# A change to a kernel

A Trainium2 kernel in Tile for eight cores. Each change is traced through the code before it is run; then its result is given, and at the end why.

## The inputs

From the reference program:

~~~python
kernel_name = 'mk_conv_preact_d1_conv_nchw128_15c5c1'
_drawn_inputs = setup_float32
def setup_float32(seed: int = 0):
    np.random.seed(seed)
    _w = jnp.asarray
    def _rec_inputs():
        import jax
        import jax.numpy as jnp
        _gk = jax.random.key(0)
        x = -9.26e-05 + 0.9999 * jax.random.normal(jax.random.fold_in(_gk, 1), (128, 128, 48, 48), jnp.float32)
        return x
    x = _rec_inputs()
    def _L0_conv_setup():
        import jax, jax.numpy as jnp
        import numpy as np
        B, H, W = (128, 48, 48)
        CEN_IN, CEN_OUT, DIR_IN, DIR_OUT, CEN_K, DIR_K = (32, 32, 24, 24, 3, 5)
        C_IN = CEN_IN + 4 * DIR_IN
        def _dwconv(x, k):
            C = x.shape[1]
            return jax.lax.conv_general_dilated(x, k[:, None], window_strides=(1, 1), padding='SAME', dimension_numbers=('NCHW', 'OIHW', 'NCHW'), feature_group_count=C)
        key = jax.random.key(0)
        ks = jax.random.split(key, 8)
        s = 0.1
        return {'x': jax.random.normal(ks[0], (B, C_IN, H, W), dtype=jnp.float32), 'cen_tensor': jax.random.normal(ks[1], (CEN_IN, CEN_K, CEN_K), dtype=jnp.float32) * s, 'dir_tensor': jax.random.normal(ks[2], (DIR_IN, DIR_K), dtype=jnp.float32) * s, 'cen2cen': jax.random.normal(ks[3], (CEN_OUT, CEN_IN), dtype=jnp.float32) * s, 'par2cen': jax.random.normal(ks[4], (CEN_OUT, DIR_IN), dtype=jnp.float32) * s, 'dia2cen': jax.random.normal(ks[5], (CEN_OUT, DIR_IN), dtype=jnp.float32) * s, 'cen2dir': jax.random.normal(ks[6], (DIR_OUT, CEN_IN), dtype=jnp.float32) * s, 'dir2dir': jax.random.normal(ks[7], (DIR_OUT, DIR_IN), dtype=jnp.float32) * s}
    _L0_conv_all = _L0_conv_setup()
    _L0_conv_in = {k: v for k, v in _L0_conv_all.items() if k in ('cen_tensor', 'dir_tensor', 'cen2cen', 'par2cen', 'dia2cen', 'cen2dir', 'dir2dir', )}
    del _L0_conv_all
    return {
        "x": x,
        "L0_conv_cen_tensor": _L0_conv_in["cen_tensor"],
        "L0_conv_dir_tensor": _L0_conv_in["dir_tensor"],
        "L0_conv_cen2cen": _L0_conv_in["cen2cen"],
        "L0_conv_par2cen": _L0_conv_in["par2cen"],
        "L0_conv_dia2cen": _L0_conv_in["dia2cen"],
        "L0_conv_cen2dir": _L0_conv_in["cen2dir"],
        "L0_conv_dir2dir": _L0_conv_in["dir2dir"],
    }
def setup_float32(seed=0):
    import zlib
    import numpy as np
    out = dict(_drawn_inputs(seed))
    spreads = {}
    factors = {}
    for name, (base, spread) in spreads.items():
        noise = np.random.default_rng([zlib.crc32(name.encode()), seed]).standard_normal(out[name].shape)
        drawn = base * np.exp(spread * noise) if base else spread * noise
        out[name] = jnp.asarray(drawn.astype(out[name].dtype))
    for name, factor in factors.items():
        out[name] = (out[name] * factor).astype(out[name].dtype)
    return out
def setup_inputs():
    return {k: jnp.asarray(v).astype(jnp.bfloat16) for k, v in setup_float32(0).items()}
~~~

## The kernel

This version passes the check below.

~~~python
import numpy as np
from concourse import mybir
import concourse.bass as bass
from concourse.expressions import smin, smax
from concourse.libnrt import PhysicalAddress, logical_to_physical_core_id, get_dma_mask_from_physical
bf = mybir.dt.bfloat16
f32 = mybir.dt.float32
ET = mybir.EngineType
AF = mybir.ActivationFunctionType
OP = mybir.AluOpType
HW = 2304
NSLOT = 22
OWN = 3
NBUF = 4
STAG = 3
RING = 3
R1_SLOTS = (0, 1, 2, 3, 4, 6, 8, 10, 12, 14, 16)
ALL_FAR = (0, 4, 5, 6)
def active_sets():
    sets, k = [], 0
    for s in range(NSLOT):
        cores = [0] if s < OWN else []
        cores += [1] if s in R1_SLOTS else []
        cores += [2, 3]
        skip = None
        if s not in ALL_FAR:
            skip = 4 + k % 4
            k += 1
        sets.append(cores + [c for c in (4, 5, 6, 7) if c != skip])
    return sets
ACTIVE = active_sets()
FIRST_IMG = [1 + sum(len(a) for a in ACTIVE[:s]) for s in range(NSLOT + 1)]
assert FIRST_IMG[-1] == 129
def input_shard_spec():
    return {}
def taps():
    c = [(dy, dx) for dy in (-1, 0, 1) for dx in (-1, 0, 1)]
    c.sort(key=lambda t: t != (0, 0))
    lst = [(0, (t[0] + 1) * 3 + t[1] + 1, t[0], t[1]) for t in c]
    dirs = {2: lambda k: (0, k - 2), 3: lambda k: (k - 2, 0), 4: lambda k: (k - 2, k - 2), 1: lambda k: (k - 2, 2 - k)}
    for seg in (2, 3, 4, 1):
        for k in (0, 1, 3, 4, 2):
            lst.append((seg, k) + dirs[seg](k))
    return lst
TAPS = taps()
NT = len(TAPS)
PER = 2 * NT
SEG_C0 = (0, 96, 32, 56, 80)
def image_of(s, core):
    return (FIRST_IMG[s] + ACTIVE[s].index(core)) % 128
def entries(s):
    return [c for c in ACTIVE[s] if c > 0]
def local(ch):
    return ch if ch < 32 else ch - 96 if ch >= 104 else (ch - 32) % 24
def seg_of(ch):
    return 0 if ch < 32 else (2, 3, 4, 1)[(ch - 32) // 24]
def kernel(tc, ins, outs):
    nc = tc.nc
    x = ins["x"]
    out = outs[0]
    ov = out.rearrange("b c h w -> b c (h w)")
    W = {k.replace("L0_conv_", ""): v for k, v in ins.items()}
    pid = nc.sync.partition_id()
    e = np.zeros((32, 8, 128), np.float32)
    for k in range(32):
        e[k, 0, k] = 1
    for j in range(4):
        for k in range(24):
            e[k, 1, 32 + 24 * j + k] = 1
            e[k, 2 + j, 32 + 24 * j + k] = 1
    for q in range(4):
        for k in range(32):
            e[k, 6, 32 * q + k] = 1
            if k < 24:
                e[k, 7, 32 * q + 8 + k] = 1
    consts = nc.inline_tensor(e.astype(mybir.dt.np(bf)))
    fc = np.zeros((128, 128 + 10 + 5), np.float32)
    for ch in range(128):
        for m in range(128):
            if local(ch) // 4 == (m % 32) // 4:
                fc[ch, m] = 0.25
        fc[ch, 128 + 2 * seg_of(ch): 130 + 2 * seg_of(ch)] = 1.0
    for p in range(128):
        l = p % 32
        for s in range(5):
            pad = (s == 1 and l < 8) or (s >= 2 and l >= 24)
            fc[p, 138 + s] = 1.0 if pad else 1e-5
    fcd = nc.inline_tensor(fc)
    with tc.sbuf_pool(name="one", bufs=1) as one, tc.sbuf_pool(name="op", bufs=5) as opool, \
            tc.sbuf_pool(name="sm", bufs=3) as sm, tc.sbuf_pool(name="rv", bufs=1) as rvp, \
            tc.psum_pool(name="cv", bufs=7) as cvp, tc.psum_pool(name="sp", bufs=1) as spp:
        cst = one.tile([32, 8, 128], bf, name="cst")
        fct = one.tile([128, 143], f32, name="fct")
        z = one.tile([32, 7, 4, 32], bf, name="z")
        zt = one.tile([32, 14], bf, name="zt")
        tapv = one.tile([128, 19], f32, name="tapv")
        at = [one.tile([128, 128], bf, name=f"at{s}") for s in range(5)]
        wt = [one.tile([128, 128], bf, name=f"wt{t}") for t in range(NT)]
        raws = [one.tile([128, 5, 16, 48], bf, name=f"raw{k}") for k in range(NBUF)]
        ress = [one.tile([128, HW], bf, name=f"res{k}") for k in range(NBUF)]
        dummy = one.tile([128, 1], f32, name="dummy")
        def load_from(i, b, img):
            raw, res = raws[i % NBUF], ress[i % NBUF]
            if i == 0:
                for h in range(2):
                    src = bass.AP(b.tensor, b.offset + 1152 * h, [[HW, 128], [1, 1152]])
                    nc.sync.dma_start(out=res[:, 1152 * h:1152 * h + 1152], in_=src)
            else:
                nc.sync.dma_start(out=res[:], in_=b.rearrange("b c h w -> (b c) (h w)"))
            if img not in (0, 127):
                for s in (0, 2, 3, 4, 1):
                    src = bass.AP(b.tensor, b.offset + (SEG_C0[s] * HW - 96), [[576, 4], [HW, 32], [1, 768]])
                    dst = raw[:, s].rearrange("p a b -> p (a b)")
                    nc.sync.dma_start(out=dst, in_=src)
                return
            for s0, ns, c0, cs in ((0, 2, 0, 96), (2, 3, 32, 24)):
                for q in range(4):
                    r0, r1 = max(12 * q - 2, 0), min(12 * q + 14, 48)
                    l0 = r0 - (12 * q - 2)
                    n = (r1 - r0) * 48
                    src = bass.AP(b.tensor, b.offset + (c0 * HW + r0 * 48), [[HW, 32], [cs * HW, ns], [1, n]])
                    dst = raw[32 * q:32 * q + 32, s0:s0 + ns, l0:l0 + r1 - r0, :].rearrange("p s a b -> p s (a b)")
                    nc.sync.dma_start(out=dst, in_=src)
        def load(i):
            idx = pid + FIRST_IMG[i]
            for c in range(8):
                if c not in ACTIVE[i]:
                    idx = idx - smin(smax(pid - c, 0), 1)
            load_from(i, x[bass.ds(idx, 1)], None)
        bns = {}
        def bn(i, k):
            if k == 0:
                bns[i] = sm.tile([128, 6, 6], f32, name="bn")
            nc.vector.bn_stats(out=bns[i][:, k], in_=ress[i % NBUF][:, 384 * k:384 * k + 384])
        def aggr(i):
            mv = sm.tile([128, 2], f32, name="mv")
            st = sm.tile([128, 5, 2], f32, name="st")
            nc.vector.bn_aggr(out=mv[:], in_=bns.pop(i)[:].rearrange("p a b -> p (a b)"))
            nc.vector.scalar_tensor_tensor(out=mv[:, 1:2], in0=mv[:, 0:1], scalar=mv[:, 0:1], in1=mv[:, 1:2], op0=OP.mult, op1=OP.add)
            nc.vector.tensor_tensor(out=st[:], in0=fct[:, 128:138].rearrange("p (a b) -> p a b", b=2),
                                    in1=mv[:].unsqueeze(1).broadcast_to([128, 5, 2]), op=OP.mult)
            return st
        def stats_mm(st):
            sp = spp.tile([128, 5, 2], f32, name="sp")
            nc.tensor.matmul(sp[:].rearrange("p a b -> p (a b)"), fct[:, 0:128], st[:].rearrange("p a b -> p (a b)"), start=True, stop=True)
            return sp
        def post1(sp):
            m2 = sm.tile([128, 5], f32, name="m2")
            sd = sm.tile([128, 5], f32, name="sd")
            mean = sm.tile([128, 5], f32, name="mean")
            nc.vector.tensor_copy(out=mean[:], in_=sp[:, :, 0])
            nc.vector.scalar_tensor_tensor(out=m2[:], in0=mean[:], scalar=-1.0, in1=mean[:], op0=OP.mult, op1=OP.mult)
            nc.vector.tensor_tensor(out=m2[:], in0=sp[:, :, 1], in1=m2[:], op=OP.add)
            nc.vector.scalar_tensor_tensor(out=m2[:], in0=m2[:], scalar=0.0, in1=fct[:, 138:143], op0=OP.max, op1=OP.add)
            nc.scalar.sqrt(out=sd[:], in_=m2[:])
            return mean, sd
        def post2(i, mean, sd, order):
            raw = raws[i % NBUF]
            rs = sm.tile([128, 5], f32, name="rs")
            nbias = sm.tile([128, 5], f32, name="nbias")
            nc.vector.reciprocal(out=rs[:], in_=sd[:])
            nc.vector.scalar_tensor_tensor(out=nbias[:], in0=mean[:], scalar=-1.0, in1=rs[:], op0=OP.mult, op1=OP.mult)
            for s, eng in order:
                v = raw[:, s].rearrange("p a b -> p (a b)")
                if eng == "v":
                    nc.vector.tensor_scalar(out=v, in0=v, scalar1=rs[:, s:s + 1], scalar2=nbias[:, s:s + 1], op0=OP.mult, op1=OP.add)
                else:
                    nc.scalar.activation(out=v, in_=v, func=AF.Identity, scale=rs[:, s:s + 1], bias=nbias[:, s:s + 1])
        def setup_dma():
            nc.vector.memset(z[:], 0.0)
            nc.vector.memset(zt[:], 0.0)
            nc.vector.memset(dummy[:], 1.0)
            nc.scalar.dma_start(out=zt[:, 0:9], in_=W["cen_tensor"].rearrange("c a b -> c (a b)"))
            nc.scalar.dma_start(out=zt[0:24, 9:14], in_=W["dir_tensor"][:])
            nc.gpsimd.dma_start(out=cst[:], in_=consts[:])
            for k, nm in enumerate(("cen2cen", "cen2dir", "par2cen", "dir2dir", "dia2cen")):
                o, n = W[nm].shape
                wb = W[nm][:]
                eng = nc.scalar if k < 2 else nc.gpsimd
                eng.dma_start(out=z[0:o, k, :, 0:n], in_=bass.AP(wb.tensor, wb.offset, [[n, o], [0, 4], [1, n]]))
            nc.gpsimd.dma_start(out=fct[:], in_=fcd[:])
            nc.scalar.sqrt(out=dummy[:], in_=dummy[:])
            nc.gpsimd.tensor_copy(out=z[:, 5, :, 8:32], in_=z[:, 3, :, 0:24])
            nc.gpsimd.tensor_copy(out=z[:, 6, :, 8:32], in_=z[:, 4, :, 0:24])
        def setup_w1():
            rep = lambda m: z[:, m].rearrange("p a b -> p (a b)")
            tp = spp.tile([128, 19], f32, name="sp")
            nc.tensor.matmul(tp[:, 0:14], cst[:, 6], zt[:], start=True, stop=True)
            nc.tensor.matmul(tp[:, 14:19], cst[:, 7], zt[:, 9:14], start=True, stop=True)
            nc.scalar.copy(out=tapv[:], in_=tp[:])
            comp = {0: ((0, 0), (1, 1)), 2: ((2, 0), (3, 2)), 3: ((2, 0), (3, 3)), 4: ((4, 0), (3, 4)), 1: ((6, 0), (5, 5))}
            for s in (0, 2, 3, 4, 1):
                ps = cvp.tile([128, 512], f32, name="cv")
                for n, (m, ei) in enumerate(comp[s]):
                    nc.tensor.matmul(ps[:, 0:128], rep(m), cst[:, ei], start=(n == 0), stop=(n == 1))
                nc.scalar.copy(out=at[s][:], in_=ps[:, 0:128])
                if s == 0:
                    tap_weights("a", range(0, 5))
        def tap_weights(eng, ts):
            for t in ts:
                s, k, dy, dx = TAPS[t]
                col = k if s == 0 else (14 + k if s == 1 else 9 + k)
                sc = tapv[:, col:col + 1]
                if eng == "a":
                    nc.scalar.activation(out=wt[t][:], in_=at[s][:], func=AF.Copy, scale=sc)
                else:
                    e = nc.vector if eng == "v" else nc.gpsimd
                    e.tensor_scalar(out=wt[t][:], in0=at[s][:], scalar1=sc, scalar2=None, op0=OP.mult)
        ps_of, o_of = {}, {}
        def step(q, g):
            i, r = divmod(g, PER)
            ch, t = divmod(r, NT)
            raw, res = raws[i % NBUF], ress[i % NBUF]
            if t == 0:
                ps_of[q] = cvp.tile([128, 512], f32, name="cv")
            ps = ps_of[q]
            s, k, dy, dx = TAPS[t]
            ra, rb = 12 * q + 6 * ch, 12 * q + 6 * ch + 6
            a = max(ra, -dy, 0) - ra
            b = min(rb, 48 - dy) - ra
            ca, cb = max(0, -dx), min(48, 48 - dx)
            pv = ps[:, 0:288].rearrange("p (a b) -> p a b", b=48)[:, a:b, ca:cb]
            l = 6 * ch + 2
            rv = raw[32 * q:32 * q + 32, s, l + a + dy:l + b + dy, ca + dx:cb + dx]
            nc.tensor.matmul(pv, wt[t][32 * q:32 * q + 32, :], rv, start=(t == 0), stop=(t == NT - 1))
            if t == NT - 1:
                sl = slice(ra * 48, rb * 48)
                if i == 0:
                    if (i, ch) not in o_of:
                        o_of[(i, ch)] = opool.tile([128, 4, 288], bf, name=f"oh{ch}", bufs=1)
                    ot = o_of[(i, ch)][:, q]
                else:
                    if i not in o_of:
                        o_of[i] = opool.tile([128, HW], bf, name="o")
                    ot = o_of[i][:, sl]
                nc.vector.tensor_tensor(out=ot, in0=ps[:, 0:288], in1=res[:, sl], op=OP.add)
        recv = rvp.tile([128, RING, 7, HW], bf, name="recv")
        def route(arm, core):
            d = logical_to_physical_core_id(arm.logical - arm.logical % 8 + core, 0)
            return dict(pid=PhysicalAddress.from_phys(d, 0).pnc, routing_id=arm.pa.rid,
                        dma_engine_mask=get_dma_mask_from_physical(arm.pa.phys, d))
        def runs(cores):
            out_runs = []
            for c in cores:
                if out_runs and out_runs[-1][-1] == c - 1:
                    out_runs[-1].append(c)
                else:
                    out_runs.append([c])
            return out_runs
        INC = lambda c: 16 if c < 4 else 8
        def exchange(cc, data, half1, credit, s, half=None, fetch=None):
            ents = entries(s)
            b = s % RING
            if half is not None:
                groups = [[c] for c in ents]
            elif s < OWN + 1:
                groups = [[c] for c in ents]
            else:
                groups = runs([c for c in ents if c < 4]) + runs([c for c in ents if c >= 4])
            w = slice(None) if half is None else slice(half * 1152, half * 1152 + 1152)
            for arm in tc.SwitchCoreId([ET.Pool, ET.SP], n=128):
                r = arm.logical % 8
                if fetch is not None and r in ACTIVE[fetch]:
                    img = image_of(fetch, r)
                    load_from(fetch, x[img:img + 1], img)
                if r == 0:
                    hv = lambda img: ov[img].rearrange("c (q k n) -> c k q n", q=4, k=2)[:, half]
                    if half is not None:
                        for q in range(4):
                            nc.sync.dma_start(out=hv(image_of(s, 0))[:, q], in_=o_of[(0, half)][:, q])
                    elif s < OWN:
                        nc.sync.dma_start(out=ov[image_of(s, 0)], in_=o_of[s][:])
                    cc.wait_entry_barrier(synchronizes=[])
                    for g in groups:
                        n = len(g)
                        for c in g:
                            sem = (half1 if half else data[b])[c - 1]
                            cc.wait_inc(sem, INC(c), acquire=[recv[:, b, c - 1, w]])
                        img = image_of(s, g[0])
                        if [image_of(s, c) for c in g] != list(range(img, img + n)):
                            for c in g:
                                nc.sync.dma_start(out=ov[image_of(s, c)], in_=recv[:, b, c - 1])
                        elif half is not None:
                            nc.sync.dma_start(out=hv(img), in_=recv[:, b, g[0] - 1, w].rearrange("p (q n) -> p q n", q=4))
                        else:
                            nc.sync.dma_start(out=ov[img:img + n].rearrange("b c f -> c b f"), in_=recv[:, b, g[0] - 1:g[0] - 1 + n])
                    if half != 0:
                        for c in ents:
                            if any(c in ACTIVE[s2] for s2 in range(s + RING, NSLOT, RING)):
                                cc.remote_sem_update(credit[b], **route(arm, c), release=[recv[:, b, c - 1]])
                elif r in ents:
                    if any(r in ACTIVE[s2] for s2 in range(s - RING, -1, -RING)):
                        cc.wait_inc(credit[b], INC(r), block_collective=True)
                    sem = (half1 if half else data[b])[r - 1]
                    src = o_of[s][:] if half is None else o_of[(0, half)][:].rearrange("p a b -> p (a b)")
                    cc.remote_dma(recv[:, b, r - 1, w], src, remote_sem=sem, **route(arm, 0))
                else:
                    cc.wait_entry_barrier(synchronizes=[])
        STEADY = ((0, "v"), (2, "a"), (3, "a"), (4, "a"), (1, "a"))
        FIRST = ((0, "v"), (2, "a"), (3, "v"), (4, "a"), (1, "v"))
        N = NSLOT
        with tc.manual_schedule(engines={ET.PE, ET.DVE, ET.Activation, ET.Pool}), \
                tc.collective(replica_groups=[list(range(8))], shared_outs=[recv[:]], sems=8 * RING + 7,
                              alternate_barrier_sems=True) as cc:
            sems = list(cc.sems)
            data = [sems[7 * b:7 * b + 7] for b in range(RING)]
            half1 = sems[7 * RING:7 * RING + 7]
            credit = sems[7 * RING + 7:]
            send = lambda s, half=None, fetch=None: exchange(cc, data, half1, credit, s, half, fetch if fetch is not None and fetch < N else None)
            setup_dma()
            load(0)
            load(1)
            load(2)
            setup_w1()
            for k in range(6):
                bn(0, k)
            st = aggr(0)
            tap_weights("p", range(19, NT))
            tap_weights("a", range(5, 9))
            tap_weights("v", range(9, 13))
            nc.gpsimd.memset(ress[3][:], 0.0)
            nc.gpsimd.memset(raws[3][:], 0.0)
            ms = post1(stats_mm(st))
            post2(0, *ms, FIRST)
            tap_weights("v", range(13, 19))
            BN_AT = (9, 12, 15, 18, 21, 24)
            for t in range(PER * N + 3 * STAG):
                i, r = divmod(t, PER)
                if i < N:
                    if i + 1 < N:
                        if r in BN_AT:
                            bn(i + 1, BN_AT.index(r))
                        if r == 27:
                            st = aggr(i + 1)
                        if r == 38:
                            ms = post1(stats_mm(st))
                        if r == 44:
                            post2(i + 1, *ms, STEADY)
                for q in range(4):
                    g = t - STAG * q
                    if 0 <= g < PER * N:
                        step(q, g)
                if t == NT + 3 * STAG:
                    send(0, 0, 3)
                if r == 10 and i >= 1:
                    send(i - 1, 1 if i == 1 else None, i + 3)
            send(N - 1)
~~~

## The check

Each version is built for the chip and then run in the instruction-level simulator with its race detector on. The run must end, and the outputs must be finite and agree with the reference within bounds. A version can fail by a data race, a semaphore race, a deadlock, NaN or inf, wrong values, a read of memory that it has not written, or a refusal by the build. The simulator fills memory that was never written with NaN and refuses most reads of bytes that still belong to an earlier tile. Tile gives a tile its slot at its first write; tiles of one tag take their slots in the order in which the code first writes them, while other ready work may be reordered; a deadlock over slots is found when the kernel is built.

## Change 1, to the kernel above

~~~diff
--- before.py
+++ after.py
@@ -99,19 +99,19 @@
         raws = [one.tile([128, 5, 16, 48], bf, name=f"raw{k}") for k in range(NBUF)]
         ress = [one.tile([128, HW], bf, name=f"res{k}") for k in range(NBUF)]
         dummy = one.tile([128, 1], f32, name="dummy")
-        def load_from(i, b, img):
+        def load_from(eng, i, b, img):
             raw, res = raws[i % NBUF], ress[i % NBUF]
             if i == 0:
                 for h in range(2):
                     src = bass.AP(b.tensor, b.offset + 1152 * h, [[HW, 128], [1, 1152]])
-                    nc.sync.dma_start(out=res[:, 1152 * h:1152 * h + 1152], in_=src)
+                    eng.dma_start(out=res[:, 1152 * h:1152 * h + 1152], in_=src)
             else:
-                nc.sync.dma_start(out=res[:], in_=b.rearrange("b c h w -> (b c) (h w)"))
+                eng.dma_start(out=res[:], in_=b.rearrange("b c h w -> (b c) (h w)"))
             if img not in (0, 127):
                 for s in (0, 2, 3, 4, 1):
                     src = bass.AP(b.tensor, b.offset + (SEG_C0[s] * HW - 96), [[576, 4], [HW, 32], [1, 768]])
                     dst = raw[:, s].rearrange("p a b -> p (a b)")
-                    nc.sync.dma_start(out=dst, in_=src)
+                    eng.dma_start(out=dst, in_=src)
                 return
             for s0, ns, c0, cs in ((0, 2, 0, 96), (2, 3, 32, 24)):
                 for q in range(4):
@@ -120,13 +120,13 @@
                     n = (r1 - r0) * 48
                     src = bass.AP(b.tensor, b.offset + (c0 * HW + r0 * 48), [[HW, 32], [cs * HW, ns], [1, n]])
                     dst = raw[32 * q:32 * q + 32, s0:s0 + ns, l0:l0 + r1 - r0, :].rearrange("p s a b -> p s (a b)")
-                    nc.sync.dma_start(out=dst, in_=src)
+                    eng.dma_start(out=dst, in_=src)
         def load(i):
             idx = pid + FIRST_IMG[i]
             for c in range(8):
                 if c not in ACTIVE[i]:
                     idx = idx - smin(smax(pid - c, 0), 1)
-            load_from(i, x[bass.ds(idx, 1)], None)
+            load_from(nc.sync, i, x[bass.ds(idx, 1)], None)
         bns = {}
         def bn(i, k):
             if k == 0:
@@ -248,6 +248,7 @@
                     out_runs.append([c])
             return out_runs
         INC = lambda c: 16 if c < 4 else 8
+        CREDIT = 2
         def exchange(cc, data, half1, credit, s, half=None, fetch=None):
             ents = entries(s)
             b = s % RING
@@ -262,7 +263,7 @@
                 r = arm.logical % 8
                 if fetch is not None and r in ACTIVE[fetch]:
                     img = image_of(fetch, r)
-                    load_from(fetch, x[img:img + 1], img)
+                    load_from(nc.gpsimd, fetch, x[img:img + 1], img)
                 if r == 0:
                     hv = lambda img: ov[img].rearrange("c (q k n) -> c k q n", q=4, k=2)[:, half]
                     if half is not None:
@@ -284,16 +285,16 @@
                             nc.sync.dma_start(out=hv(img), in_=recv[:, b, g[0] - 1, w].rearrange("p (q n) -> p q n", q=4))
                         else:
                             nc.sync.dma_start(out=ov[img:img + n].rearrange("b c f -> c b f"), in_=recv[:, b, g[0] - 1:g[0] - 1 + n])
-                    if half != 0:
-                        for c in ents:
-                            if any(c in ACTIVE[s2] for s2 in range(s + RING, NSLOT, RING)):
-                                cc.remote_sem_update(credit[b], **route(arm, c), release=[recv[:, b, c - 1]])
+                    if half != 0 and s + RING < NSLOT:
+                        cc.remote_sem_update_broadcast(credit[b], release=[recv[:, b]])
                 elif r in ents:
-                    if any(r in ACTIVE[s2] for s2 in range(s - RING, -1, -RING)):
-                        cc.wait_inc(credit[b], INC(r), block_collective=True)
+                    if s >= RING:
+                        cc.wait_inc(credit[b], CREDIT, block_collective=True)
                     sem = (half1 if half else data[b])[r - 1]
                     src = o_of[s][:] if half is None else o_of[(0, half)][:].rearrange("p a b -> p (a b)")
                     cc.remote_dma(recv[:, b, r - 1, w], src, remote_sem=sem, **route(arm, 0))
+                elif s >= RING:
+                    cc.wait_inc(credit[b], CREDIT, block_collective=True)
                 else:
                     cc.wait_entry_barrier(synchronizes=[])
         STEADY = ((0, "v"), (2, "a"), (3, "a"), (4, "a"), (1, "a"))
~~~

### Trace

1. The hunks in order.
 - `load_from` takes `eng`; its three `dma_start` forms into `raws[i % NBUF]` and `ress[i % NBUF]` use it.
 - `load(i)` passes `nc.sync`.
 - `CREDIT = 2` is new.
 - The prefetch in `exchange` passes `nc.gpsimd`.
 - Core 0's per-core `remote_sem_update(credit[b], ...)` becomes one `remote_sem_update_broadcast(credit[b], release=[recv[:, b]])` when `half != 0 and s + RING < NSLOT`.
 - Senders wait `CREDIT` whenever `s >= RING`.
 - Cores outside `ents` also wait `CREDIT` for `s >= RING`, and use the entry barrier only for smaller `s`.

2. Operands of the moved loads. Destination and source are both bf16, in SBUF and DRAM, and the Trainium skill's DMA page gives GpSimd plain copies. One `raw` segment is 4 x 32 runs of 768 elements, so 128 runs. `res` is 128 rows of 2304 bf16. The edge form is taken for `img in (0, 127)` and writes 32 partitions at 2 or 3 runs each. No cast and no transpose occur, so the operands are legal.

3. Do the moved loads overwrite live data? `send(i - 1, ..., i + 3)` at r = 10 writes buffer (i+3) % 4 = (i-1) % 4. Image i-1's last step for q = 3 falls at t = 50i - 1 + 9, that is r = 8 of trip i. All its `nc.tensor.matmul` reads and `res` reads are therefore written before the load, and they are accesses to tiles whose dependencies are tracked. For fetch 3, at t = 25 + 9 = 34, the buffer is `raws[3]`; only the two `nc.gpsimd.memset` calls touched it. The same tracked tiles order those, whichever queue issues the DMA. Image i+3's first `bn` comes at trip i+2, r = 9, so the loads also precede their readers in the code. This suspicion closes.

4. Can Pool block itself, with loads now behind credit waits? In one `exchange` the load of slot s+4 is issued before the wait for slot s. The load for s+5 sits behind the wait for s. That wait needs core 0's broadcast of s-3, which needs data of s-3 from its entries. Those sends needed images no later than s-2, whose loads were issued at s-5 or before. Each wait depends only on smaller slots: s = 3 on broadcast 0, s = 12 on 9, s = 21 on 18. Core 0 computes only slots 0 to 2, and its later arms carry no load. No cycle is present.

5. Counts of the credits. Broadcasts happen once for each s = 0..18; s = 0 only in its second half. Waits on cores 1 to 7 happen once for each s = 3..21. Bank 0 gets broadcasts 0, 3, 6, 9, 12, 15, 18 and waits 3, 6, ..., 21: seven each. Bank 1 has broadcasts 1 to 16 (six) and waits 4 to 19 (six); bank 2 likewise six and six. The number of waits equals the number of broadcasts on every non-zero core.

6. Is 2 the amount one broadcast adds? The old constant `INC(c)` was 16 or 8 for a single-target update, and the old data waits still use it. The printed lines do not give the broadcast's increment, and the Trainium skill does not say. A deliberate separate constant is consistent with a different amount, but nothing printed settles it; the verdict cannot rest there.

7. Release range. `release=[recv[:, b]]` covers all seven entries, among them those not received in this slot. Core 0's stores out of `recv[:, b, c - 1]` are issued before it in the arm, and the release names a superset of the old ranges. The next writer of an entry waits for the credit of s-3, and the stores of s-3 are inside that release. An inactive entry holds only older data, already covered by an earlier release. No loss of ordering on `recv` itself follows.

8. How many credits can be outstanding at one core? Under the old code, core 0 credited c only after `cc.wait_inc(sem, INC(c), ...)` for c in `ents`, so c had sent, and c had consumed its previous credit before sending. At most one was in flight per core and bank. Under the new code the broadcast at s goes to cores outside `ents(s)` as well.

9. Run it for core 1, bank 2. `R1_SLOTS` has 2 and 8, not 5. At s = 2 core 1 sends; core 0 broadcasts credit A after that. At s = 5 core 1 only executes `cc.wait_inc(credit[b], CREDIT, block_collective=True)` and sends nothing. Core 0 at s = 5 collects data from cores 2, 3 and three of 4 to 7, then broadcasts credit B. Nothing in that chain comes from core 1's wait. What core 1 last told core 0 is its slot 4 data, sent before its slot 5 arm. So B may reach core 1's `credit[2]` before its wait for A is over.

10. Does something else close it? Data of slot 5 from core 2 shows that core 2 got A, not that core 1 did. `wait_entry_barrier(synchronizes=[])` on core 0 is called in each arm, but core 1's arm no longer calls it at s = 5, and the printed lines show no per-exchange acknowledgement. The same opening exists for the skipped far core: slot 3, the second slot outside `ALL_FAR`, skips core 5, so broadcast 3 can overtake core 5's wait for broadcast 0. Late slots are worse: core 1 is idle from 17 to 21, so credits 14 to 18 need no reply from it at all.

11. Does an early B matter? If the count is cumulative, a whole A followed by a whole B would still satisfy the wait properly. But a target of 2 may be made of single increments, and the Trainium skill's DMA page warns that two transfers in flight on one semaphore let later completions fill an earlier wait's count. Arrival of A at core 1 is not proved before B is issued. Core 1's wait can then be met by increments of two different broadcasts.

12. Weighing. The loads, the counts and the `recv` ranges close. What remains open is the increment of the broadcast, which is unprinted, and the idle cores' credit waits, which core 0 does not hear about before broadcasting again into the same semaphore. A check for waits that different increments can meet would be expected to point at `credit[b]` on an idle core; a pass would need the broadcasts to count as ordered among themselves. The forecast is a semaphore race, with limited certainty.

Verdict before the run: it fails with a semaphore race (chance of passing: 42 in 100).

### Result

The version failed with a semaphore race.

~~~text
concourse.bass_interp.WorkerRaceCondition: Worker process crashed during simulation: 7 (exit code 1)
Worker 7 raised bass_rust.SemaphoreRace: Pool (I-37417) waits for semaphore $129 collective_28_88 >= 2, which can be met by core 0 (I-1645) (incremented it to 2) and also by core 0 (I-5535) (incremented it to 4): on hardware the wait may pass after either.
~~~

## Trying a fix

Steps 9 to 11 found it. `CREDIT` 2 is the >= 2 on core 7; both increments, to 2 and 4, are core 0's. Index 28 is likely `credit[0]`, where core 7 idles at slot 15. A semaphore per broadcast separates them without needing an idle core's reply.

~~~diff
--- before.py
+++ after.py
@@ -287,13 +287,13 @@
                             nc.sync.dma_start(out=ov[img:img + n].rearrange("b c f -> c b f"), in_=recv[:, b, g[0] - 1:g[0] - 1 + n])
                     if half != 0 and s + RING < NSLOT:
-                        cc.remote_sem_update_broadcast(credit[b], release=[recv[:, b]])
+                        cc.remote_sem_update_broadcast(credit[s], release=[recv[:, b]])
                 elif r in ents:
                     if s >= RING:
-                        cc.wait_inc(credit[b], CREDIT, block_collective=True)
+                        cc.wait_inc(credit[s - RING], CREDIT, block_collective=True)
                     sem = (half1 if half else data[b])[r - 1]
                     src = o_of[s][:] if half is None else o_of[(0, half)][:].rearrange("p a b -> p (a b)")
                     cc.remote_dma(recv[:, b, r - 1, w], src, remote_sem=sem, **route(arm, 0))
                 elif s >= RING:
-                    cc.wait_inc(credit[b], CREDIT, block_collective=True)
+                    cc.wait_inc(credit[s - RING], CREDIT, block_collective=True)
                 else:
                     cc.wait_entry_barrier(synchronizes=[])
@@ -302,5 +302,5 @@
         N = NSLOT
         with tc.manual_schedule(engines={ET.PE, ET.DVE, ET.Activation, ET.Pool}), \
-                tc.collective(replica_groups=[list(range(8))], shared_outs=[recv[:]], sems=8 * RING + 7,
+                tc.collective(replica_groups=[list(range(8))], shared_outs=[recv[:]], sems=7 * RING + 7 + NSLOT - RING,
                               alternate_barrier_sems=True) as cc:
             sems = list(cc.sems)
~~~

Broadcasts 0 to 18 each get one of 19 credit semaphores, and slots 3 to 21 wait on index `s - RING`, so no later broadcast can meet a wait. The collective now asks for 47 semaphores instead of 31, which may exceed an unprinted limit. Core 0 announces no credit; if the broadcast also reaches core 0, the padding at the join could show a second fault. The pairing itself is exact. Chance of passing: 66 in 100.

The patched version failed with a semaphore race.

~~~text
concourse.bass_interp.WorkerRaceCondition: Worker process crashed during simulation: 1 (exit code 1)
Worker 1 raised bass_rust.SemaphoreRace: SP (I-103171) waits for semaphore $147 collective_46_88 >= 2, which can be met by core 0 (I-23040) (incremented it to 2) and also by Pool (I-56281) (incremented it to 4): on hardware the wait may pass after either.
~~~

### A second try, on top of the first

The reported meeting of two broadcasts is gone; a second fault now shows. The first cause misplaced it: if worker numbers start at 1, Worker 7 is core 6, idle at slot 3 and met by broadcasts 0 and 3. Worker 1 is then core 0. Index 46 is 7 * 3 + 7 + 18, so `credit[18]`. Core 0's own broadcast at slot 18 reaches itself as well and adds 2. At slot 21 every arm but that of `r == 0` announces `CREDIT`, so the join likely pads core 0 by 2 on Pool, up to 4. The closing SP wait for 2 can be met by either. `remote_sem_update_broadcast` set this off, since the old updates named only other cores. Core 0 has to announce the same counts; that mends indices 0 to 17 as well.

~~~diff
--- before.py
+++ after.py
@@ -273,4 +273,6 @@
                         nc.sync.dma_start(out=ov[image_of(s, 0)], in_=o_of[s][:])
                     cc.wait_entry_barrier(synchronizes=[])
+                    if s >= RING:
+                        cc.wait_inc(credit[s - RING], CREDIT, block_collective=True)
                     for g in groups:
                         n = len(g)
~~~

All arms now announce 2 on `credit[s - RING]` for slots 3 to 21, so no padding is left beside core 0's own broadcast. Core 0 waits only for a broadcast it issued three slots earlier, which closes no cycle. The risk is the reading of the workers: if the broadcast skips core 0, this wait never ends. The message's two sources, one remote and one on Pool, speak for the reading. Chance of passing: 84 in 100.

The patched version passed the check.

The run confirms separate semaphores together with core 0's count. Separate semaphores without that count were the first try, which met the second fault; the patched version was not run on a chip. The patch cures the fault and keeps the broadcast and the loads on Pool. It costs 16 more semaphores (47 against 31) and holds core 0's later broadcasts behind a Pool wait. The first try's "the >= 2 on core 7" is false: "core 7 idles at slot 15" is true of `ACTIVE`, but a wait for 2 that is met at 2 or at 4 is the first wait on `credit[0]`, in slot 3, where core 6 is the only idle core from 1 to 7. Worker 7 is therefore core 6.

## Why change 1 failed

The detector reports a remote increment when nothing orders whether it lands before or after a wait on its semaphore. An increment is safe if ordered after the wait, or after the increments that the wait counted. Core 0's next broadcast on a bank needs data only from `entries(s)`, so it is ordered after a sender's wait, but neither after an idle core's wait nor after the landing there of the broadcast that this wait counted. The old code credited only cores that would send again on that bank, after their latest send.

The second fault has its own rule. Where arms announce different totals for one semaphore, the join pads the others up to the largest, and the end of the kernel waits for every announced count. A core that the broadcast itself reaches must therefore announce the count, or the padding comes on top of the real increment.

The early-passing wait guards no write by the idle core. The first message reports the missing order and no wrong value.

On a chip. Only the checker objects to this; by the code and the pages no harm to the result on a chip follows (not run).

The trace in hindsight. The forecast was right; steps 9 and 10 decided it by finding the unacknowledged wait on idle cores. False: step 1, "three `dma_start` forms": the diff changes four; and "Cores outside `ents` also wait `CREDIT`": core 0 is outside `ents` too and does not wait. Step 3, "t = 50i - 1 + 9" and "t = 25 + 9 = 34": `NT` is 9 + 20 = 29 and `PER` is 58, so 58i + 8 and 29 + 9 = 38; r = 8 still holds. Step 4, "Core 0 computes only slots 0 to 2": `step` runs outside the arms on every core for every slot, and core 0 only loads and stores images of its own for slots 0 to 2; that it carries no later load still holds. Step 9, "three of 4 to 7": slot 5 is in `ALL_FAR`, so all four. Step 10, "the second slot outside `ALL_FAR`, skips core 5": slot 3 is the third and skips core 6. Step 5 balances the counts on "every non-zero core", which is right, but leaves out core 0, where the second fault lay. The result settles step 6: one broadcast adds 2. Step 11's mixed increments rested on an unprinted way of adding 2; the message needs only whole broadcasts.

To carry over. When per-core credits become one broadcast, check for each core that takes no part in a slot whether the next broadcast to that semaphore is ordered after its wait on the credit, or after the increments that this wait counts, and check that the broadcasting core announces the count if the broadcast reaches it too.
